# A change to a kernel

A Trainium2 kernel in raw Bass. Each change is traced through the code before it is run; then its result is given, and at the end why.

## The inputs

From the reference program:

~~~python
kernel_name = 'mk_xattn_ffn_d2_seqx_r8_79aa1a'
~~~

The reference program's inputs, by name, type and shape:

~~~text
x: float32 [32, 128, 128]
ctx_1024: float32 [32, 128, 128]
mask_Bx1xSxS2_ik0: int32 [32, 1, 128, 128]
L0_xattn_Wqkv: float32 [384, 128]
L0_xattn_Wout: float32 [128, 128]
L0_xattn_b_out: float32 [128]
L0_xattn_Wgate: float32 [128, 128]
L0_xattn_b_gate: float32 [128]
L0_xattn_gamma: float32 [128]
L0_xattn_beta: float32 [128]
L0_ffn_wqkv: float32 [2, 128, 1536]
L0_ffn_q_scale: float32 [2, 64]
L0_ffn_k_scale: float32 [2, 64]
L0_ffn_wo: float32 [2, 512, 128]
L0_ffn_ln_g: float32 [2, 128]
L0_ffn_ln_b: float32 [2, 128]
L0_ffn_w1: float32 [2, 128, 682]
L0_ffn_b1: float32 [2, 682]
L0_ffn_w2: float32 [2, 341, 128]
L0_ffn_b2: float32 [2, 128]
L1_xattn_Wq: float32 [128, 128]
L1_xattn_bq: float32 [128]
L1_xattn_Wk: float32 [128, 128]
L1_xattn_bk: float32 [128]
L1_xattn_Wv: float32 [128, 128]
L1_xattn_bv: float32 [128]
L1_xattn_Wo: float32 [128, 128]
L1_xattn_bo: float32 [128]
L1_ffn_gate_w: float32 [128, 8]
L1_ffn_gate_b: float32 [8]
L1_ffn_sw1: float32 [128, 128]
L1_ffn_sb1: float32 [128]
L1_ffn_sw2: float32 [128, 128]
L1_ffn_sb2: float32 [128]
L1_ffn_w1: float32 [8, 128, 128]
L1_ffn_b1: float32 [8, 128]
L1_ffn_w2: float32 [8, 128, 128]
L1_ffn_b2: float32 [8, 128]
~~~

## The kernel

This version passes the check below. Parts that the changes do not touch are left out, as marked.

~~~python
from contextlib import ExitStack
import concourse.bass as bass
import numpy as np
from concourse import mybir
F32 = mybir.dt.float32
BF16 = mybir.dt.bfloat16
I32 = mybir.dt.int32
U32 = mybir.dt.uint32
ALU = mybir.AluOpType
ACT = mybir.ActivationFunctionType
AX = mybir.AxisListType
P = 128
NSEQ = 32
PAIRS = NSEQ // 2
GROUP = 4
STEPS = NSEQ // GROUP // 2
NH, ND = 16, 8
WH, WD = 8, 64
SLOT = 64
LAYERS = 2
HID = 341
CHUNKS = [(0, 128), (128, 128), (256, HID - 256)]
EXPERTS = 8
EPS = 1e-5
MASKED = -1e9
CF = {}
# ... lines 27 to 31 left out
CF_COLS = _at
CB = {}
# ... lines 34 to 37 left out
CB_COLS = _at
def settle(eng, passed):
    eng.sem_inc(passed, 1)
class Chain:
    def __init__(self, eng, sem, step, per_step):
        self.eng, self.sem, self.base, self.per_step, self.n = eng, sem, step * per_step, per_step, 0
# ... lines 44 to 46 left out
    def wait(self):
        self.eng.wait_ge(self.sem, self.base + self.n)
    def end(self):
        assert self.n == self.per_step, (self.n, self.per_step)
def slot_head(slot):
    return 8 * (slot // 8) + 2 * (slot % 4) + slot % 8 // 4
def within(p, count):
    return not isinstance(p, int) or 0 <= p < count
# ... lines 55 to 57 left out
def run_steps(eng, step, count, ahead, behind):
    for it in range(-ahead, behind):
        step(it)
    with eng.Fori(behind, count - ahead) as it:
        step(it)
    for it in range(count - ahead, count + behind):
        step(it)
def narrow_stage(nc, g, first):
    tag = "n1_" if first else "n2_"
    with ExitStack() as ctx:
        def sb(name, shape, dt):
            return ctx.enter_context(nc.sbuf_tensor(tag + name, shape, dt))
        def ps(name, shape, dt):
            return ctx.enter_context(nc.psum_tensor(tag + name, shape, dt))
        used = []
        def sem(name):
            used.append(nc.alloc_semaphore(tag + name))
            return used[-1]
# ... lines 76 to 82 left out
        NORMS = 2 if first else 1
# ... lines 84 to 134 left out
        def heads(ap, n=4):
            return ap.unsqueeze(1).broadcast_to([P, n, P])
# ... lines 137 to 213 left out
            def row_max(p, c, u):
                dve.wait_ge(scores_ready, p * 4 + 2 * c + u + 1)
                dve.tensor_reduce(negmax[u][:, 8 * c:8 * c + 8], tile[u][:, :].rearrange("p (h k) -> p h k", h=8),
                                  AX.X, ALU.max, negate=True).then_inc(max_done, 1)
# ... lines 218 to 233 left out
            def divide(p, u, ch):
                dve.wait_ge(o_ready, p * 2 + u + 1)
                o = obank[u][:, :].rearrange("p (h r) -> p h r", r=32)
                ch.tag(dve.reciprocal(rsum[u][:, :], o[:, :, ND]))
                ch.wait()
                dve.tensor_tensor(att[u][:, :].rearrange("p (h r) -> p h r", r=ND), o[:, :, 0:ND],
                                  rsum[u][:, :].unsqueeze(2).broadcast_to([P, NH, ND]),
                                  ALU.mult).then_inc(att_ready, 1)
# ... lines 242 to 398 left out
        def _(act):
            if first:
                act.wait_ge(g["tables_loaded"], g["tables_count"])
            def step(it):
                norm, project, after = it + 2, it + 1, it - 1
                if within(it, PAIRS):
                    for u in range(2):
                        act.wait_ge(stackT_ready, it * 2 + u + 1)
                        act.activation(kT[u][:, :, :].rearrange("p h k -> p (h k)"),
                                       tile[u][:, 512:1024].bitcast(BF16), ACT.Copy).then_inc(kT_ready, 1)
                if within(project, PAIRS):
                    for u in range(2):
                        act.wait_ge(zT_ready, project * 2 + u + 1)
                        zT = front[u][:, 0:2 * P]
                        out = xT[u][:, :, :].rearrange("p s t -> p (s t)")
                        if first:
                            act.activation(out, zT, ACT.Identity, scale=g["cols"][:, 0:1],
                                           bias=g["cols"][:, 1:2]).then_inc(xT_ready, 1)
                        else:
                            act.activation(out, zT, ACT.Copy).then_inc(xT_ready, 1)
                    for u in range(2):
                        act.wait_ge(qkv_ready, project * 2 + u + 1)
                        wait_of(act, vaug_ready, project - 1, 2, u + 1)
                        act.activation(v_next[u][:, :], front[u][:, 2 * P:3 * P], ACT.Copy).then_inc(v_ready, 1)
                if within(norm, PAIRS) and not first:
                    wait_of(act, zT_ready, norm - 1, 2, 2)
                    for u in range(2):
                        act.activation(z_in[u][:, 1, :], ctx_all[:, 2 * norm + u, :], ACT.Copy).then_inc(ctx_ready, 1)
                if within(after, PAIRS):
                    for u in range(2):
                        act.wait_ge(attT_psum, after * 2 + u + 1)
                        act.activation(attT[u][:, :], obank[u][:, 0:P], ACT.Copy).then_inc(attT_ready, 1)
                    if first:
                        for u in range(2):
                            act.wait_ge(ao_ready, after * 2 + u + 1)
                            act.activation(aoT[u][:, :], obank[u][:, P:2 * P], ACT.Identity,
                                           bias=g["cols"][:, 2:3]).then_inc(aoT_ready, 1)
                        for u in range(2):
                            act.wait_ge(gate_psum, after * 2 + u + 1)
                            act.activation(gate[u][:, :], obank[u][:, 384:512], ACT.Tanh,
                                           scale=0.5).then_inc(gate_ready, 1)
                if within(it, PAIRS):
                    for c in range(2):
                        for u in range(2):
                            act.wait_ge(shifted_ready, it * 4 + 2 * c + u + 1)
                            act.activation(prob[u][:, 8 * c:8 * c + 8, :].rearrange("p h q -> p (h q)"),
                                           tile[u][:, :], ACT.Exp).then_inc(exp_done, 1)
                    for u in range(2):
                        act.wait_ge(pv_ready, it * 2 + u + 1)
                        act.activation(oT[u][:, :, :].rearrange("p g q -> p (g q)"), obank[u][:, :],
                                       ACT.Copy).then_inc(oT_ready, 1)
            run_steps(act, step, PAIRS, 2, 1)
        @block.tensor
        def _(pe):
# ... lines 453 to 482 left out
            def scores(p, u, c):
                if c == 0:
                    pe.wait_ge(qT_ready, p * 2 + u + 1)
                    pe.wait_ge(kT_ready, p * 2 + u + 1)
                else:
                    pe.wait_ge(max_done, p * 4 + u + 1)
                for half in range(2):
                    if not first:
                        pe.matmul(tile[u][:, 512 * half:512 * half + 512], identb,
                                  heads(g["neg_mask"][:, 2 * p + u, :]), start=True, stop=False,
                                  skip_group_check=True)
                for j in range(8):
                    slot = 4 * (j % 2) + j // 2
                    q, k = stack_pair(u, slot_head(8 * c + slot))
                    last = pe.matmul(tile[u][:, P * slot:P * (slot + 1)], q, k, start=first, stop=True,
                                     skip_group_check=True)
                last.then_inc(scores_ready, 1)
# ... lines 500 to 539 left out
            def transpose_attended(p, u):
                pe.wait_ge(att_ready, p * 2 + u + 1)
                pe.transpose(obank[u][:, 0:P], att[u][:, :], ident).then_inc(attT_psum, 1)
            def project_attended(p, u):
                pe.wait_ge(attT_ready, p * 2 + u + 1)
                if first:
                    pe.matmul(obank[u][:, 2 * P:3 * P], ones_row[0:1, :], g["row_n1"][0:1, 0:P],
                              start=True, stop=False)
                    pe.matmul(obank[u][:, 2 * P:3 * P], attT[u][:, :], wout, start=False, stop=True)
                    pe.matmul(obank[u][:, P:2 * P], wout, attT[u][:, :], start=True,
                              stop=True).then_inc(ao_ready, 1)
                else:
                    pe.matmul(obank[u][:, P:2 * P], ones_row[0:1, :], g["row_n2"][0:1, 3 * P:4 * P],
                              start=True, stop=False)
                    pe.matmul(obank[u][:, P:2 * P], attT[u][:, :], wout, start=False,
                              stop=True).then_inc(ao_ready, 1)
# ... lines 556 to 560 left out
            def step(it):
                project, after = it + 1, it - 1
                is_now, is_next, is_last = within(it, PAIRS), within(project, PAIRS), within(after, PAIRS)
                if is_now:
                    for u in range(2):
# ... lines 566 to 569 left out
                for u in range(2):
                    if is_last:
                        turn_back(after, u)
                    if is_now:
                        scores(it, u, 0)
                for u in range(2):
                    if is_next:
                        project_inputs(project, u)
                    if is_now:
                        scores(it, u, 1)
                if is_last:
                    for u in range(2):
                        transpose_attended(after, u)
                    for u in range(2):
                        project_attended(after, u)
                if is_last and first:
                    for u in range(2):
                        project_gate(after, u)
                if is_now:
                    for u in range(2):
                        pe.wait_ge(shift_ready, it * 2 + u + 1)
                        pe.transpose(tile[u][0:2 * NH, 0:64].bitcast(BF16),
                                     shift[u][:, :, :].rearrange("p t h -> p (t h)"), identb).then_inc(shiftT_psum, 1)
                    for u in range(2):
                        shifted_scores(it, u, 0)
                    for u in range(2):
                        shifted_scores(it, u, 1)
                        values(it, u, 0)
                    for u in range(2):
                        values(it, u, 1).then_inc(pv_ready, 1)
            run_steps(pe, step, PAIRS, 2, 1)
    nc.clear_and_free_semaphores(used)
    nc.all_engine_barrier()
def mask_stage(nc, g):
    N = 2 * GROUP
    with ExitStack() as ctx:
        row_max = ctx.enter_context(nc.sbuf_tensor("mk_row_max", [P, NSEQ], F32))
        mask = ctx.enter_context(nc.sbuf_tensor("mk_mask", [P, NSEQ, P], I32))
        turned = [ctx.enter_context(nc.psum_tensor(f"mk_turned{k}", [P, 512], F32)) for k in range(NSEQ // N)]
        mask_loaded = [ctx.enter_context(nc.semaphore(f"mk_mask_loaded{k}")) for k in range(NSEQ // N)]
        neg_mask_ready = ctx.enter_context(nc.semaphore("mk_neg_mask_ready"))
        row_max_ready = ctx.enter_context(nc.semaphore("mk_row_max_ready"))
        turned_ready = ctx.enter_context(nc.semaphore("mk_turned_ready"))
        block = ctx.enter_context(nc.Block())
        parts = [slice(N * k, N * (k + 1)) for k in range(NSEQ // N)]
        @block.sync
        def _(sp):
            for k, seqs in enumerate(parts):
                sp.dma_start(mask[:, seqs, :], g["d_mask"][seqs, 0, :, :].rearrange("b q k -> q b k")
                             ).then_inc(mask_loaded[k], 16)
        @block.vector
        def _(dve):
            for k, seqs in enumerate(parts):
                dve.wait_ge(mask_loaded[k], 16)
                dve.tensor_scalar(g["neg_mask"][:, seqs, :], mask[:, seqs, :], 0.0, MASKED, ALU.is_equal,
                                  ALU.mult).then_inc(neg_mask_ready, 1)
            for k, seqs in enumerate(parts):
                dve.wait_ge(neg_mask_ready, k + 1)
                dve.tensor_reduce(row_max[:, seqs], g["neg_mask"][:, seqs, :], AX.X, ALU.max).then_inc(
                    row_max_ready, 1)
            dve.wait_ge(row_max_ready, NSEQ // N)
            dve.tensor_scalar(g["q_scale"][:, :, 0], row_max[:, :], 0.0, float(ND) ** -0.5, ALU.is_equal, ALU.mult)
        @block.tensor
        def _(pe):
            for k, seqs in enumerate(parts):
                pe.wait_ge(neg_mask_ready, k + 1)
                for n in range(N):
                    last = pe.transpose(turned[k][:, :].bitcast(BF16)[:, n * P:(n + 1) * P],
                                        g["neg_mask"][:, N * k + n, :], g["cb"][:, CB["ident"]])
                last.then_inc(turned_ready, 1)
        @block.scalar
        def _(act):
            for k, seqs in enumerate(parts):
                act.wait_ge(turned_ready, k + 1)
                act.activation(g["neg_maskT"][:, seqs, :].rearrange("p n q -> p (n q)"),
                               turned[k][:, :].bitcast(BF16), ACT.Copy)
WIDE_SEMS = ["wqkv_loaded", "wo_loaded", "gain_loaded", "tables_ready", "dve_rot", "pool_norm", "zc_ready",
             "raw_ready", "square_ready", "norm2_ready", "half_turn_ready", "inv_norm_ready", "rot_ready",
             "scores_ready", "max_ready", "exp_done", "inv_sum_ready", "prob_ready", "probT_psum", "first_probT_ready",
             "second_probT_ready",
             "pv_ready", "out_ready", "z_done", "edge_ready", "zT_ready", "hT_ready", "qk_ready", "v_psum", "v_ready", "v_taken",
             "qkT_psum", "qkT_ready", "attT_ready"]
def wide_stage(nc, g, layer, s):
    with ExitStack() as ctx:
        def sb(name, shape, dt):
            return ctx.enter_context(nc.sbuf_tensor("w_" + name, shape, dt))
        def ps(name, shape, dt):
            return ctx.enter_context(nc.psum_tensor("w_" + name, shape, dt))
        z_all, cf, cb = g["z"], g["cf"], g["cb"]
        ident, identb = cf[:, CF["ident"]], cb[:, CB["ident"]]
        band = cb[:, CB["band"]]
        IN = WH * WD
        wqkv = sb("wqkv", [P, 3 * IN], F32)
        wo = sb("wo", [P, 4, P], F32)
        qk_gain = sb("qk_gain", [P, 2, WD], F32)
        rot_c = sb("rot_c", [P, 2, WD], F32)
        rot_s = sb("rot_s", [P, 2, WD], F32)
        zc = [sb(f"zc{u}", [P, P], F32) for u in range(2)]
        hT = [sb(f"hT{u}", [P, P], F32) for u in range(2)]
        square = [sb(f"square{u}", [P, 2 * IN], F32) for u in range(2)]
        raw = [sb(f"raw{u}", [P, 2 * IN], F32) for u in range(2)]
        rot = [sb(f"rot{u}", [P, 2 * IN], F32) for u in range(2)]
        half_turn = [sb(f"half_turn{u}", [P, 2 * IN], F32) for u in range(2)]
        norm2 = [sb(f"norm2{u}", [P, 2 * WH], F32) for u in range(2)]
        clipped = [sb(f"clipped{u}", [P, 2 * WH], F32) for u in range(2)]
        inv_norm = [sb(f"inv_norm{u}", [P, 2 * WH], F32) for u in range(2)]
        qkT = [sb(f"qkT{u}", [P, WH, P], F32) for u in range(2)]
        v_next = [sb(f"v_next{u}", [P, IN], F32) for u in range(2)]
        value = [sb(f"value{u}", [P, WH, WD], F32) for u in range(2)]
        negmax = [sb(f"negmax{u}", [P, WH], F32) for u in range(2)]
        prob = [sb(f"prob{u}", [P, WH, P], F32) for u in range(2)]
        probT = [sb(f"probT{u}", [P, WH, P], F32) for u in range(2)]
        row_sum = [sb(f"row_sum{u}", [P, WH], F32) for u in range(2)]
        inv_sum = [sb(f"inv_sum{u}", [P, WH], F32) for u in range(2)]
        attT = [sb(f"attT{u}", [P, 4, P], F32) for u in range(2)]
        qk_bank = ps("qk_bank", [P, 2 * IN], F32)
        v_bank = ps("v_bank", [P, IN], F32)
        tile = [ps(f"tile{u}", [P, 1024], F32) for u in range(2)]
        obank = ps("obank", [P, 512], F32)
        block = ctx.enter_context(nc.Block())
        n0 = layer * PAIRS
        def wait(eng, name, p, per_step, k):
            if not isinstance(p, int) or p >= 0:
                eng.wait_ge(s[name], (n0 + p) * per_step + k)
        @block.sync
        def _(sp):
            one = bass.ds(layer, 1)
            sp.dma_start(wqkv[:, :], g["d_wqkv"][one, :, :].rearrange("a p n -> p (a n)")).then_inc(
                s["wqkv_loaded"], 16)
            sp.dma_start(wo[:, :, :], g["d_wo"][one, :, :].rearrange("a (c p) n -> p (a c) n", p=P)).then_inc(
                s["wo_loaded"], 16)
            for k, name in enumerate(("d_qs", "d_ks")):
                sp.dma_start(qk_gain[:, k, :], g[name][one, :].broadcast_to([P, WD])).then_inc(s["gain_loaded"], 16)
        @block.vector
        def _(dve):
            for u in range(2):
                dve.memset(hT[u][WD:P, 0:1], 0.0).then_inc(s["edge_ready"], 1)
            dve.wait_ge(s["gain_loaded"], 32 * layer + 32)
            gain = qk_gain[:, :, :].rearrange("p a (t r) -> p a t r", t=2)
            dve.tensor_tensor(rot_c[:, :, :], qk_gain[:, :, :],
                              cf[:, CF["xpos_c"]].rearrange("p (a r) -> p a r", a=2), ALU.mult)
            dve.tensor_tensor(rot_s[:, :, :].rearrange("p a (t r) -> p a t r", t=2), gain[:, :, ::-1, :],
                              cf[:, CF["xpos_s"]].rearrange("p (a t r) -> p a t r", a=2, t=2),
                              ALU.mult).then_inc(s["tables_ready"], 1)
            dve.wait_ge(s["tables_ready"], layer + 1)
            settle(dve, g["passed"])
            def norms_and_cosines(p, u, ch):
                wait(dve, "raw_ready", p, 2, u + 1)
                wait(dve, "qkT_psum", p - 1, 2, u + 1)
                for a in range(2):
                    by_head = lambda buf: buf[u][:, a * IN:(a + 1) * IN].rearrange("p (h r) -> p h r", h=WH)
                    last = dve.tensor_tensor(by_head(rot), by_head(raw),
                                             rot_c[:, a, :].unsqueeze(1).broadcast_to([P, WH, WD]), ALU.mult)
                ch.tag(last)
            def squared_norms(p, u):
                wait(dve, "square_ready", p, 2, u + 1)
                dve.tensor_reduce(norm2[u][:, :], square[u][:, :].rearrange("p (h r) -> p h r", r=WD), AX.X,
                                  ALU.add).then_inc(s["norm2_ready"], 1)
            def add_sines(p, u, ch):
                wait(dve, "half_turn_ready", p, 2, u + 1)
                ch.wait()
                ch.tag(dve.tensor_tensor(rot[u][:, :], rot[u][:, :], half_turn[u][:, :], ALU.add))
            def normalise(p, u, ch):
                ch.wait()
                wait(dve, "inv_norm_ready", p, 2, u + 1)
                by_head = rot[u][:, :].rearrange("p (h r) -> p h r", r=WD)
                dve.tensor_tensor(by_head, by_head, inv_norm[u][:, :].unsqueeze(2).broadcast_to([P, 2 * WH, WD]),
                                  ALU.mult).then_inc(s["rot_ready"], 1)
            def row_max(p, u):
                wait(dve, "scores_ready", p, 2, u + 1)
                dve.tensor_reduce(negmax[u][:, :], tile[u][:, :].rearrange("p (h k) -> p h k", h=WH), AX.X,
                                  ALU.max, negate=True).then_inc(s["max_ready"], 1)
            def divide(p, u):
                for half in range(2):
                    slots = slice(4 * half, 4 * half + 4)
                    wait(dve, "exp_done", p, 4, 2 * u + half + 1)
                    dve.reciprocal(inv_sum[u][:, slots], row_sum[u][:, slots]).then_inc(s["inv_sum_ready"], 1)
                    wait(dve, "inv_sum_ready", p, 4, 2 * u + half + 1)
                    dve.tensor_tensor(prob[u][:, slots, :], prob[u][:, slots, :],
                                      inv_sum[u][:, slots].unsqueeze(2).broadcast_to([P, 4, P]),
                                      ALU.mult).then_inc(s["prob_ready"], 1)
            def take_first_probT(p):
                wait(dve, "probT_psum", p, 2, 1)
                dve.tensor_copy(probT[0][:, :, :].rearrange("p h q -> p (h q)"), tile[0][:, :]).then_inc(
                    s["first_probT_ready"], 1)
            def add_to_z(p, u):
                wait(dve, "out_ready", p, 2, u + 1)
                zb = z_all[:, 2 * p + u, :]
                dve.tensor_tensor(zb, zb, obank[:, 0:P], ALU.add).then_inc(s["z_done"], 1)
            def step(it):
                project, after = it + 1, it - 1
                is_now, is_next, is_last = within(it, PAIRS), within(project, PAIRS), within(after, PAIRS)
                if is_next:
                    ch = Chain(dve, s["dve_rot"], n0 + project, 4)
                    norms_and_cosines(project, 0, ch)
                    squared_norms(project, 0)
                    add_sines(project, 0, ch)
                if is_now:
                    row_max(it, 0)
                    divide(it, 0)
                if is_next:
                    normalise(project, 0, ch)
                if is_now:
                    row_max(it, 1)
                if is_last:
                    add_to_z(after, 0)
                if is_next:
                    norms_and_cosines(project, 1, ch)
                    squared_norms(project, 1)
                if is_now:
                    divide(it, 1)
                    take_first_probT(it)
                if is_last:
                    add_to_z(after, 1)
                if is_next:
                    add_sines(project, 1, ch)
                    normalise(project, 1, ch)
                    ch.end()
            run_steps(dve, step, PAIRS, 1, 1)
        @block.gpsimd
        def _(pool):
            pool.wait_ge(s["tables_ready"], layer + 1)
            settle(pool, g["passed"])
            def half_turns(p, u):
                wait(pool, "raw_ready", p, 2, u + 1)
                for a in range(2):
                    for t in range(2):
                        half = lambda buf, t: buf[u][:, a * IN:(a + 1) * IN].rearrange(
                            "p (h t r) -> p h t r", h=WH, t=2)[:, :, t, :]
                        table = rot_s[:, a, t * WD // 2:(t + 1) * WD // 2].unsqueeze(1).broadcast_to(
                            [P, WH, WD // 2])
                        last = pool.tensor_tensor(half(half_turn, t), half(raw, 1 - t), table, ALU.mult)
                last.then_inc(s["half_turn_ready"], 1)
            def take_values(p, u):
                wait(pool, "v_ready", p, 2, u + 1)
                wait(pool, "pv_ready", p - 1, 2, u + 1)
                settle(pool, g["passed"])
                pool.tensor_scalar(value[u][:, :, :].rearrange("p h r -> p (h r)"), v_next[u][:, :], 1.0, 0.0,
                                   ALU.mult, ALU.add).then_inc(s["v_taken"], 1)
            def inverse_norms(p, u, ch):
                wait(pool, "norm2_ready", p, 2, u + 1)
                settle(pool, g["passed"])
                ch.tag(pool.tensor_scalar(clipped[u][:, :], norm2[u][:, :], 1e-24, 1.0, ALU.max, ALU.mult))
                ch.wait()
                pool.tensor_tensor(inv_norm[u][:, :], clipped[u][:, :], g["minus_half"][:, 0:2 * WH],
                                   ALU.pow).then_inc(s["inv_norm_ready"], 1)
            def step(it):
                project = it + 1
                if within(project, PAIRS):
                    ch = Chain(pool, s["pool_norm"], n0 + project, 2)
                is_now, is_next = within(it, PAIRS), within(project, PAIRS)
                if is_next:
                    half_turns(project, 0)
                if is_now:
                    take_values(it, 0)
                if is_next:
                    inverse_norms(project, 0, ch)
                if is_next:
                    half_turns(project, 1)
                if is_now:
                    take_values(it, 1)
                if is_next:
                    inverse_norms(project, 1, ch)
                    ch.end()
            run_steps(pool, step, PAIRS, 1, 1)
        @block.scalar
        def _(act):
            act.wait_ge(s["edge_ready"], 2 * layer + 2)
            settle(act, g["passed"])
            def copy_z(p, u):
                act.activation(zc[u][:, :], z_all[:, 2 * p + u, :], ACT.Copy).then_inc(s["zc_ready"], 1)
            def shift_tokens(p, u):
                wait(act, "zT_ready", p, 1, 1)
                at = P * u
                act.activation(hT[u][0:WD, :], v_bank[0:WD, at:at + P], ACT.Copy)
                act.activation(hT[u][WD:P, 1:P], v_bank[WD:P, at:at + P - 1], ACT.Copy).then_inc(s["hT_ready"], 1)
            def take_qk(p, u):
                wait(act, "qk_ready", p, 2, u + 1)
                wait(act, "rot_ready", p - 1, 2, u + 1)
                act.activation(raw[u][:, :], qk_bank[:, :], ACT.Copy).then_inc(s["raw_ready"], 1)
                act.activation(square[u][:, :], qk_bank[:, :], ACT.Square).then_inc(s["square_ready"], 1)
            def take_v(p, u):
                wait(act, "v_psum", p, 2, u + 1)
                wait(act, "v_taken", p - 1, 2, u + 1)
                act.activation(v_next[u][:, :], v_bank[:, :], ACT.Copy).then_inc(s["v_ready"], 1)
            def take_qkT(p, u):
                wait(act, "qkT_psum", p, 2, u + 1)
                act.activation(qkT[u][:, :, :].rearrange("p h k -> p (h k)"), tile[u][:, :],
                               ACT.Copy).then_inc(s["qkT_ready"], 1)
            def exponentials(p, u, half):
                wait(act, "max_ready", p, 2, u + 1)
                for slot in range(4 * half, 4 * half + 4):
                    last = act.activation(prob[u][:, slot, :], tile[u][:, slot * P:(slot + 1) * P], ACT.Exp,
                                          bias=negmax[u][:, slot:slot + 1], accum_out=row_sum[u][:, slot:slot + 1])
                last.then_inc(s["exp_done"], 1)
            def take_second_probT(p):
                wait(act, "probT_psum", p, 2, 2)
                act.activation(probT[1][:, :, :].rearrange("p h q -> p (h q)"), tile[1][:, :], ACT.Copy).then_inc(
                    s["second_probT_ready"], 1)
            def take_attT(p, u):
                wait(act, "pv_ready", p, 2, u + 1)
                act.activation(attT[u][:, :, :].rearrange("p c q -> p (c q)"), obank[:, :],
                               ACT.Copy).then_inc(s["attT_ready"], 1)
            def step(it):
                project, after = it + 1, it - 1
                is_now, is_next, is_last = within(it, PAIRS), within(project, PAIRS), within(after, PAIRS)
                if is_next:
                    for u in range(2):
                        shift_tokens(project, u)
                if is_now:
                    take_qkT(it, 0)
                if is_next:
                    take_qk(project, 0)
                if is_now:
                    take_qkT(it, 1)
                if is_next:
                    take_v(project, 0)
                if is_last:
                    take_attT(after, 0)
                if is_now:
                    exponentials(it, 0, 0)
                    exponentials(it, 0, 1)
                if is_next:
                    take_qk(project, 1)
                if is_now:
                    exponentials(it, 1, 0)
                if is_last:
                    take_attT(after, 1)
                if is_now:
                    exponentials(it, 1, 1)
                if is_next:
                    take_v(project, 1)
                if is_now:
                    take_second_probT(it)
                if within(it + 2, PAIRS):
                    for u in range(2):
                        copy_z(it + 2, u)
            run_steps(act, step, PAIRS, 2, 1)
        @block.tensor
        def _(pe):
            pe.wait_ge(s["wqkv_loaded"], 16 * layer + 16)
            pe.wait_ge(s["wo_loaded"], 16 * layer + 16)
            settle(pe, g["passed"])
            def transpose_z(p):
                wait(pe, "v_ready", p - 1, 2, 2)
                for u in range(2):
                    wait(pe, "zc_ready", p, 2, u + 1)
                    last = pe.transpose(v_bank[:, u * P:(u + 1) * P], zc[u][:, :], ident)
                last.then_inc(s["zT_ready"], 1)
            def project_qkv(p, u):
                wait(pe, "hT_ready", p, 2, 2)
                if u == 0:
                    wait(pe, "square_ready", p - 1, 2, 2)
                else:
                    wait(pe, "square_ready", p, 2, 1)
                    wait(pe, "v_ready", p, 2, 1)
                for half in range(2):
                    last = pe.matmul(qk_bank[:, 512 * half:512 * half + 512], hT[u][:, :],
                                     wqkv[:, IN * half:IN * (half + 1)], start=True, stop=True)
                last.then_inc(s["qk_ready"], 1)
                pe.matmul(v_bank[:, :], hT[u][:, :], wqkv[:, 2 * IN:3 * IN], start=True,
                          stop=True).then_inc(s["v_psum"], 1)
            def transpose_qk(p, u):
                wait(pe, "rot_ready", p, 2, u + 1)
                wait(pe, ("first_probT_ready", "second_probT_ready")[u], p - 1, 1, 1)
                for j in range(WH):
                    last = pe.transpose(tile[u][:, j * P:(j + 1) * P], rot[u][:, j * P:(j + 1) * P], ident)
                last.then_inc(s["qkT_psum"], 1)
            def scores(p, u):
                wait(pe, "qkT_ready", p, 2, u + 1)
                for half in range(2):
                    bank = tile[u][:, 512 * half:512 * half + 512]
                    pe.matmul(bank, identb, band.unsqueeze(1).broadcast_to([P, 4, P]), start=True, stop=False,
                              skip_group_check=True)
                for j in range(8):
                    slot = 4 * (j % 2) + j // 2
                    h = slot_head(slot)
                    rows = slice(WD * (h % 2), WD * (h % 2) + WD)
                    last = pe.matmul(tile[u][:, P * slot:P * (slot + 1)], qkT[u][rows, h // 2, :],
                                     qkT[u][rows, WH // 2 + h // 2, :], start=False, stop=True,
                                     skip_group_check=True)
                last.then_inc(s["scores_ready"], 1)
            def transpose_prob(p, u):
                for slot in range(WH):
                    if slot % 4 == 0:
                        wait(pe, "prob_ready", p, 4, 2 * u + slot // 4 + 1)
                    last = pe.transpose(tile[u][:, slot * P:(slot + 1) * P], prob[u][:, slot, :], ident)
                last.then_inc(s["probT_psum"], 1)
            def times_values(p, u):
                wait(pe, ("first_probT_ready", "second_probT_ready")[u], p, 1, 1)
                wait(pe, "v_taken", p, 2, u + 1)
                if u == 0:
                    wait(pe, "z_done", p - 1, 2, 2)
                else:
                    wait(pe, "z_done", p, 2, 1)
                for h in range(WH):
                    row, at = WD * (h % 2), P * (h // 2)
                    last = pe.matmul(obank[row:row + WD, at:at + P], value[u][:, h, :],
                                     probT[u][:, 4 * (h % 2) + h // 2, :], start=True, stop=True)
                last.then_inc(s["pv_ready"], 1)
            def project_attended(p, u):
                wait(pe, "attT_ready", p, 2, u + 1)
                for c in range(4):
                    last = pe.matmul(obank[:, 0:P], attT[u][:, c, :], wo[:, c, :], start=(c == 0), stop=(c == 3))
                last.then_inc(s["out_ready"], 1)
            def step(it):
                project, after = it + 1, it - 1
                is_now, is_next, is_last = within(it, PAIRS), within(project, PAIRS), within(after, PAIRS)
                if is_next:
                    transpose_z(project)
                if is_now:
                    transpose_qk(it, 0)
                if is_next:
                    project_qkv(project, 0)
                if is_now:
                    transpose_qk(it, 1)
                if is_last:
                    times_values(after, 0)
                if is_now:
                    scores(it, 0)
                if is_next:
                    project_qkv(project, 1)
                if is_now:
                    scores(it, 1)
                if is_last:
                    project_attended(after, 0)
                    times_values(after, 1)
                if is_now:
                    transpose_prob(it, 0)
                if is_last:
                    project_attended(after, 1)
                if is_now:
                    transpose_prob(it, 1)
            run_steps(pe, step, PAIRS, 1, 1)
GLU_SEMS = ["before_first", "before_rest", "w1_loaded", "w2_loaded", "b1_loaded", "ln_loaded", "first_row_zero",
            "one_row", "dve_stats", "pool_var", "stats_ready", "rstd_ready", "hn_ready", "lin_ready", "gel_ready",
            "gated_ready", "y_ready", "z_done", "turn_ready", "hT_ready", "gate_ready"]
def glu_stage(nc, g, layer, s):
    with ExitStack() as ctx:
        def sb(name, shape, dt):
            return ctx.enter_context(nc.sbuf_tensor("m_" + name, shape, dt))
        def ps(name, shape, dt):
            return ctx.enter_context(nc.psum_tensor("m_" + name, shape, dt))
        z_all, cf = g["z"], g["cf"]
        ident = cf[:, CF["ident"]]
        N = GROUP * P
        LAST = CHUNKS[2][1]
        w1 = sb("w1", [P, 2 * HID], F32)
        w2 = sb("w2", [P, 3, P], F32)
        b1 = sb("b1", [P, 2, 3], F32)
        ln = sb("ln", [P, 2], F32)
        before = sb("before", [P, NSEQ, WD], F32)
        stats = [sb(f"stats{u}", [P, GROUP, 2, 6], F32) for u in range(2)]
        mv = [sb(f"mv{u}", [P, GROUP, 2], F32) for u in range(2)]
        var_eps = [sb(f"var_eps{u}", [P, GROUP], F32) for u in range(2)]
        rstd = [sb(f"rstd{u}", [P, GROUP], F32) for u in range(2)]
        hn = [sb(f"hn{u}", [P, GROUP, P], F32) for u in range(2)]
        hT = [sb(f"hT{u}", [P, N], F32) for u in range(2)]
        gel = [sb(f"gel{i}", [P, N], F32) for i in range(2)]
        gated = [[sb(f"gated{u}{c}", [P, N], F32) for c in range(3)] for u in range(2)]
        turn = [ps(f"turn{u}", [P, N], F32) for u in range(2)]
        gate = [ps(f"gate{i}", [P, N], F32) for i in range(2)]
        lin = [ps(f"lin{i}", [P, N], F32) for i in range(2)]
        y = [ps(f"y{u}", [P, GROUP, P], F32) for u in range(2)]
        block = ctx.enter_context(nc.Block())
        n0 = layer * STEPS
        def wait(eng, name, p, per_step, k):
            if not isinstance(p, int) or p >= 0:
                eng.wait_ge(s[name], (n0 + p) * per_step + k)
        def chunk_before(eng, name, p, i):
            if not isinstance(p, int) or p > 0 or i >= 2:
                eng.wait_ge(s[name], (n0 + p) * 6 + i - 1)
        @block.sync
        def _(sp):
            one = bass.ds(layer, 1)
            first, rest = slice(0, 2 * GROUP), slice(2 * GROUP, NSEQ)
            sp.dma_start(before[1:P, first, :], z_all[0:P - 1, first, WD:P]).then_inc(s["before_first"], 16)
            for k, name in enumerate(("d_ln_g", "d_ln_b")):
                sp.dma_start(ln[:, k:k + 1], g[name][one, :].rearrange("a p -> p a")).then_inc(s["ln_loaded"], 16)
            sp.dma_start(w1[:, :], g["d_w1"][one, :, :].rearrange("a p n -> p (a n)")).then_inc(s["w1_loaded"], 16)
            sp.dma_start(before[1:P, rest, :], z_all[0:P - 1, rest, WD:P]).then_inc(s["before_rest"], 16)
            for c, (at, n) in enumerate(CHUNKS):
                for a in range(2):
                    sp.dma_start(b1[0:n, a, c:c + 1],
                                 g["d_b1"][one, a * HID + at:a * HID + at + n].rearrange("a p -> p a")).then_inc(
                        s["b1_loaded"], 16)
                sp.dma_start(w2[0:n, c, :], g["d_w2"][one, at:at + n, :].rearrange("a p n -> p (a n)")).then_inc(
                    s["w2_loaded"], 16)
            sp.dma_start(w2[LAST:LAST + 1, 2, :], g["d_b2"][one, :]).then_inc(s["w2_loaded"], 16)
        @block.vector
        def _(dve):
            dve.wait_ge(s["before_first"], 16 * layer + 16)
            dve.wait_ge(s["first_row_zero"], layer + 1)
            dve.wait_ge(s["one_row"], 2 * layer + 2)
            settle(dve, g["passed"])
            def norm_stats(p, u, ch):
                if isinstance(p, int) and p == 1 and u == 0:
                    dve.wait_ge(s["before_rest"], 16 * layer + 16)
                    settle(dve, g["passed"])
                for j in range(GROUP):
                    b = 2 * GROUP * p + (GROUP * u + j)
                    dve.bn_stats(stats[u][:, j, 0, :], z_all[:, b, 0:WD])
                    last = dve.bn_stats(stats[u][:, j, 1, :], before[:, b, :])
                ch.tag(last)
                ch.wait()
                settle(dve, g["passed"])
                for j in range(GROUP):
                    last = dve.bn_aggr(mv[u][:, j, :], stats[u][:, j, :, :].rearrange("p a b -> p (a b)"))
                last.then_inc(s["stats_ready"], 1)
            def normed(p, u):
                wait(dve, "rstd_ready", p, 2, u + 1)
                wait(dve, "turn_ready", p - 1, 2, u + 1)
                for j in range(GROUP):
                    b = 2 * GROUP * p + (GROUP * u + j)
                    dve.tensor_scalar(hn[u][:, j, 0:WD], z_all[:, b, 0:WD], mv[u][:, j, 0:1], rstd[u][:, j:j + 1],
                                      ALU.subtract, ALU.mult)
                    last = dve.tensor_scalar(hn[u][:, j, WD:P], before[:, b, :], mv[u][:, j, 0:1],
                                             rstd[u][:, j:j + 1], ALU.subtract, ALU.mult)
                last.then_inc(s["hn_ready"], 1)
            def take_hT(p, u):
                if isinstance(p, int) and p == 0 and u == 0:
                    dve.wait_ge(s["ln_loaded"], 32 * layer + 32)
                wait(dve, "turn_ready", p, 2, u + 1)
                wait(dve, "lin_ready", p - 1, 6, 3 * u + 3)
                dve.tensor_scalar(hT[u][:, :], turn[u][:, :], ln[:, 0:1], ln[:, 1:2], ALU.mult,
                                  ALU.add).then_inc(s["hT_ready"], 1)
            def gate_chunk(p, i):
                u, c, rows = i // 3, i % 3, CHUNKS[i % 3][1]
                if isinstance(p, int) and p == 0 and i == 0:
                    dve.wait_ge(s["b1_loaded"], 96 * layer + 96)
                wait(dve, "lin_ready", p, 6, i + 1)
                wait(dve, "gel_ready", p, 6, i + 1)
                wait(dve, "y_ready", p - 1, 2, u + 1)
                dve.scalar_tensor_tensor(out=gated[u][c][0:rows, :], in0=lin[i % 2][0:rows, :],
                                         scalar=b1[0:rows, 0, c:c + 1], in1=gel[i % 2][0:rows, :],
                                         op0=ALU.add, op1=ALU.mult).then_inc(s["gated_ready"], 1)
            def add_to_z(p, u):
                wait(dve, "y_ready", p, 2, u + 1)
                zs = z_all[:, bass.ds(2 * GROUP * p + GROUP * u, GROUP), :]
                dve.tensor_tensor(zs, zs, y[u][:, :, :], ALU.add).then_inc(s["z_done"], 1)
            def step(it):
                norm, after = it + 1, it - 1
                is_now, is_next, is_last = within(it, STEPS), within(norm, STEPS), within(after, STEPS)
                if is_now:
                    take_hT(it, 1)
                if is_next:
                    ch = Chain(dve, s["dve_stats"], n0 + norm, 2)
                    for u in range(2):
                        norm_stats(norm, u, ch)
                    ch.end()
                if is_now:
                    gate_chunk(it, 0)
                if is_last:
                    add_to_z(after, 1)
                if is_next:
                    normed(norm, 0)
                if is_now:
                    gate_chunk(it, 1)
                if is_next:
                    normed(norm, 1)
                if is_now:
                    gate_chunk(it, 2)
                    gate_chunk(it, 3)
                if is_next:
                    take_hT(norm, 0)
                if is_now:
                    gate_chunk(it, 4)
                    add_to_z(it, 0)
                    gate_chunk(it, 5)
            run_steps(dve, step, STEPS, 1, 1)
        @block.gpsimd
        def _(pool):
            pool.memset(before[0:1, :, :], 0.0).then_inc(s["first_row_zero"], 1)
            for u in range(2):
                pool.memset(gated[u][2][WD:P, :], 1.0).then_inc(s["one_row"], 1)
            with pool.Fori(0, STEPS) as it:
                n = n0 + it
                ch = Chain(pool, s["pool_var"], n, 2)
                for u in range(2):
                    pool.wait_ge(s["stats_ready"], n * 2 + u + 1)
                    settle(pool, g["passed"])
                    ch.tag(pool.tensor_scalar(var_eps[u][:, :], mv[u][:, :, 1], EPS, 1.0, ALU.add, ALU.mult))
                    ch.wait()
                    pool.tensor_tensor(rstd[u][:, :], var_eps[u][:, :], g["minus_half"][:, 0:GROUP],
                                       ALU.pow).then_inc(s["rstd_ready"], 1)
                ch.end()
        @block.scalar
        def _(act):
            act.wait_ge(s["b1_loaded"], 96 * layer + 96)
            settle(act, g["passed"])
            def step(it):
                for i in range(6):
                    c, rows = i % 3, CHUNKS[i % 3][1]
                    wait(act, "gate_ready", it, 6, i + 1)
                    chunk_before(act, "gated_ready", it, i)
                    act.activation(gel[i % 2][0:rows, :], gate[i % 2][0:rows, :], ACT.Gelu,
                                   bias=b1[0:rows, 1, c:c + 1]).then_inc(s["gel_ready"], 1)
            step(0)
            with act.Fori(1, STEPS) as it:
                step(it)
        @block.tensor
        def _(pe):
            def turn_tile(p, u):
                wait(pe, "hn_ready", p, 2, u + 1)
                wait(pe, "hT_ready", p - 1, 2, u + 1)
                for j in range(GROUP):
                    last = pe.transpose(turn[u][:, j * P:(j + 1) * P], hn[u][:, j, :], ident)
                last.then_inc(s["turn_ready"], 1)
            def project_chunk(p, i):
                u, c, (at, rows) = i // 3, i % 3, CHUNKS[i % 3]
                if isinstance(p, int) and p == 0 and i == 0:
                    pe.wait_ge(s["w1_loaded"], 16 * layer + 16)
                wait(pe, "hT_ready", p, 2, u + 1)
                chunk_before(pe, "gel_ready", p, i)
                pe.matmul(gate[i % 2][0:rows, :], w1[:, HID + at:HID + at + rows], hT[u][:, :], start=True,
                          stop=True).then_inc(s["gate_ready"], 1)
                chunk_before(pe, "gated_ready", p, i)
                pe.matmul(lin[i % 2][0:rows, :], w1[:, at:at + rows], hT[u][:, :], start=True,
                          stop=True).then_inc(s["lin_ready"], 1)
            def project_back(p, u):
                if isinstance(p, int) and p == 0 and u == 0:
                    pe.wait_ge(s["w2_loaded"], 64 * layer + 64)
                wait(pe, "gated_ready", p, 6, 3 * u + 3)
                wait(pe, "z_done", p - 1, 2, u + 1)
                for j in range(GROUP):
                    for c, (at, rows) in enumerate(CHUNKS):
                        rows = rows + 1 if c == 2 else rows
                        last = pe.matmul(y[u][:, j, :], gated[u][c][0:rows, j * P:(j + 1) * P], w2[0:rows, c, :],
                                         start=(c == 0), stop=(c == 2))
                last.then_inc(s["y_ready"], 1)
            def step(it):
                norm, after = it + 1, it - 1
                is_now, is_next, is_last = within(it, STEPS), within(norm, STEPS), within(after, STEPS)
                if is_now:
                    project_chunk(it, 0)
                if is_last:
                    project_back(after, 1)
                if is_now:
                    project_chunk(it, 1)
                    project_chunk(it, 2)
                    project_chunk(it, 3)
                if is_next:
                    turn_tile(norm, 0)
                    turn_tile(norm, 1)
                if is_now:
                    project_chunk(it, 4)
                    project_back(it, 0)
                    project_chunk(it, 5)
            run_steps(pe, step, STEPS, 1, 1)
def expert_stage(nc, g, out):
    with ExitStack() as ctx:
        def sb(name, shape, dt):
            return ctx.enter_context(nc.sbuf_tensor("x_" + name, shape, dt))
        def ps(name, shape, dt):
            return ctx.enter_context(nc.psum_tensor("x_" + name, shape, dt))
        def sem(name):
            return ctx.enter_context(nc.semaphore("x_" + name))
        x_all, z_all, cf = g["x"], g["z"], g["cf"]
        ident, iota = cf[:, CF["ident"]], cf[:, CF["iota"]]
        N = GROUP * P
        E, ALL = EXPERTS, EXPERTS + 1
        TILES = NSEQ // GROUP
        HALF = NSEQ // 2
        LAG = 2
# ... lines 1234 to 1325 left out
        def _(pool):
            pool.memset(weight[:, :, E:ALL], 1.0).then_inc(shared_one, 1)
        @block.sync
        def _(sp):
            with sp.Fori(0, TILES) as t:
                sp.wait_ge(y_used, t * ALL + ALL + 3)
                of = bass.ds(GROUP * t, GROUP)
                sp.dma_start(out[of, :, :].rearrange("b t d -> t b d"), x_all[:, of, :]).then_inc(stored, 16)
            sp.wait_ge(stored, 16 * TILES)
        @block.scalar
        def _(act):
            for half in range(2):
                for i in range(TILES // 2 * half, TILES // 2 * (half + 1)):
                    act.wait_ge(turn_ready, i + 1)
                    act.activation(zT_all[:, GROUP * i:GROUP * (i + 1), :].rearrange("p n t -> p (n t)"),
                                   turn[i % 2][:, :], ACT.Copy).then_inc(zT_ready, 1)
            for half in range(2):
                act.wait_ge(less_ready, half + 1)
                act.activation(raised[half][:, :, :], less[half][:, :, :], ACT.Exp).then_inc(raised_ready, 1)
            for i in range(TILES):
                act.wait_ge(weightT_psum, i + 1)
                act.activation(weightT_all[:, GROUP * i:GROUP * (i + 1), :].rearrange("p n t -> p (n t)"),
                               turn[i % 2][0:ALL, :], ACT.Copy).then_inc(weightT_all_ready, 1)
            act.wait_ge(weightT_all_ready, TILES)
            with act.Fori(0, TILES) as t:
                for e in range(ALL):
                    act.wait_ge(hid_ready, t * ALL + e + 1)
                    act.activation(hg[e % 3][:, :], hid[e % 3][:, :], ACT.Gelu,
                                   bias=b1[:, e:e + 1]).then_inc(hg_ready, 1)
                    if e == 4:
                        act.activation(weightT[:, :, :], weightT_all[:, bass.ds(GROUP * t, GROUP), :],
                                       ACT.Copy).then_inc(weightT_ready, 1)
        @block.tensor
        def _(pe):
            def route(i):
                half = i // (TILES // 2)
                pe.wait_ge(zT_ready, i + 1)
                for n in range(GROUP * i, GROUP * (i + 1)):
                    at = E * (n - HALF * half)
                    last = pe.matmul(y[half][:, at // P, at % P:at % P + E], zT_all[:, n, :], g["e_gate_w"][:, :],
                                     start=True, stop=True)
                if i % (TILES // 2) == TILES // 2 - 1:
                    last.then_inc(logits_ready, 1)
            for i in range(TILES):
                if i >= 2:
                    pe.wait_ge(zT_ready, i - 1)
                for j in range(GROUP):
                    last = pe.transpose(turn[i % 2][:, j * P:(j + 1) * P], z_all[:, GROUP * i + j, :], ident)
                last.then_inc(turn_ready, 1)
                if i:
                    route(i - 1)
            route(TILES - 1)
            for i in range(TILES):
                if i % (TILES // 2) == 0:
                    pe.wait_ge(weight_ready, i // (TILES // 2) + 1)
                    pe.wait_ge(shared_one, 1)
                if i >= 2:
                    pe.wait_ge(weightT_all_ready, i - 1)
                for j in range(GROUP):
                    last = pe.transpose(turn[i % 2][0:ALL, j * P:(j + 1) * P], weight[:, GROUP * i + j, :], ident)
                last.then_inc(weightT_psum, 1)
            def hidden(t, e):
                pe.matmul(hid[e % 3][:, :], w1[:, e, :], zT_all[:, bass.ds(GROUP * t, GROUP), :], start=True,
                          stop=True).then_inc(hid_ready, 1)
            def project(t, e):
                pe.wait_ge(hg_ready, t * ALL + e + 1)
                pe.wait_ge(y_used, t * ALL + e + 1)
                if e == E:
                    pe.wait_ge(weightT_ready, t + 1)
                for j in range(GROUP):
                    if e == E:
                        pe.matmul(y[e % 3][:, j, :], weightT[:, j, :], b2[:, :], start=True, stop=False)
                    last = pe.matmul(y[e % 3][:, j, :], hg[e % 3][:, j * P:(j + 1) * P], w2[:, e, :],
                                     start=(e < E), stop=True)
                last.then_inc(y_ready, 1)
            def step(t):
                for e in range(ALL):
                    if within(t, TILES):
                        hidden(t, e)
                    if e >= LAG:
                        if within(t, TILES):
                            project(t, e - LAG)
                    elif within(t - 1, TILES):
                        project(t - 1, ALL + e - LAG)
            run_steps(pe, step, TILES, 0, 1)
def program(nc, d, out):
    with ExitStack() as ctx:
        def sb(name, shape, dt=F32):
            return ctx.enter_context(nc.sbuf_tensor(name, shape, dt))
        def sem(name):
            return ctx.enter_context(nc.semaphore(name))
# ... lines 1417 to 1478 left out
def constants():
# ... lines 1480 to 1488 left out
    c, s = np.tile(np.concatenate([c, c], 1), (1, NH)), np.tile(np.concatenate([-s, s], 1), (1, NH))
# ... lines 1490 to 1516 left out
def kernel(**inputs):
# ... lines 1518 to 1530 left out
    d = {name: nc.dram_tensor(f"in_{name}", a.shape, mybir.dt.from_np(a.dtype), kind="ExternalInput").ap()
         for name, a in arrays.items()}
    out = nc.dram_tensor("out", (NSEQ, P, P), F32, kind="ExternalOutput").ap()
# ... lines 1534 to 1537 left out
~~~

## The check

Each version is built for the chip and then run in the instruction-level simulator with its race detector on. The run must end, and the outputs must be finite and agree with the reference within bounds. A version can fail by a data race, a semaphore race, a deadlock, NaN or inf, wrong values, a read of memory that it has not written, or a refusal by the build. The simulator fills memory that was never written with NaN and refuses most reads of bytes that still belong to an earlier tile.

## Change 1, to the kernel above

~~~diff
--- before.py
+++ after.py
@@ -766,13 +766,14 @@
                     add_sines(project, 0, ch)
                 if is_now:
                     row_max(it, 0)
-                    divide(it, 0)
-                if is_next:
-                    normalise(project, 0, ch)
-                if is_now:
-                    row_max(it, 1)
                 if is_last:
                     add_to_z(after, 0)
+                if is_now:
+                    divide(it, 0)
+                if is_next:
+                    normalise(project, 0, ch)
+                if is_now:
+                    row_max(it, 1)
                 if is_next:
                     norms_and_cosines(project, 1, ch)
                     squared_norms(project, 1)
@@ -876,6 +877,9 @@
                 if is_next:
                     for u in range(2):
                         shift_tokens(project, u)
+                if within(it + 2, PAIRS):
+                    for u in range(2):
+                        copy_z(it + 2, u)
                 if is_now:
                     take_qkT(it, 0)
                 if is_next:
@@ -901,9 +905,6 @@
                     take_v(project, 1)
                 if is_now:
                     take_second_probT(it)
-                if within(it + 2, PAIRS):
-                    for u in range(2):
-                        copy_z(it + 2, u)
             run_steps(act, step, PAIRS, 2, 1)
         @block.tensor
         def _(pe):
@@ -987,12 +988,13 @@
                     times_values(after, 0)
                 if is_now:
                     scores(it, 0)
+                if is_last:
+                    project_attended(after, 0)
                 if is_next:
                     project_qkv(project, 1)
                 if is_now:
                     scores(it, 1)
                 if is_last:
-                    project_attended(after, 0)
                     times_values(after, 1)
                 if is_now:
                     transpose_prob(it, 0)
~~~

### Trace

1. Hunks in order, all in `wide_stage`.
 - DVE `step`: `add_to_z(after, 0)` moves ahead of `divide(it, 0)`, `normalise(project, 0, ch)` and `row_max(it, 1)`. It touches `z_all`, `obank[:, 0:P]`, `out_ready`, `z_done`.
 - ACT `step`, two hunks: `copy_z(it + 2, u)` moves from the end to just after `shift_tokens`. It touches `zc[u]`, `z_all`, `zc_ready`.
 - PE `step`: `project_attended(after, 0)` moves ahead of `project_qkv(project, 1)` and `scores(it, 1)`. It touches `obank`, `attT[0]`, `wo`, `attT_ready`, `out_ready`.

2. Can DVE starve at the earlier `wait(dve, "out_ready", p, 2, u + 1)`? Take it=5, layer 0: after=4, so out_ready >= 9.
 - PE order is now transpose_z(6), transpose_qk(5,0), project_qkv(6,0), transpose_qk(5,1), times_values(4,0), scores(5,0), project_attended(4,0). The last needs attT_ready >= 9.
 - ACT reaches `take_attT(4,0)` after shift_tokens(6), copy_z(7), take_qkT(5,0), take_qk(6,0), take_qkT(5,1), take_v(6,0).
 - take_v(6,0) needs v_psum >= 13, from project_qkv(6,0), and v_taken >= 11, from Pool's take_values(5,0).
 - Pool needs raw_ready >= 13, given by take_qk(6,0), and pv_ready >= 9, given by times_values(4,0).
 - take_qkT(5,1) needs only transpose_qk(5,1), whose rot_ready 12 and second_probT_ready 5 come from the previous trip.
 
 Nothing here asks for divide(5,0), normalise(6,0), project_qkv(6,1) or scores(5,1). No cycle.

3. Does the rest of the trip move on? add_to_z(4,0) brings z_done to 9. ACT then runs exponentials(5,0,·) from max_ready 11, which row_max(5,0) signalled before add_to_z. DVE's divide(5,0) takes exp_done 21 and 22. PE's project_qkv(6,1) needs square_ready 13 and v_ready 13, both already issued on ACT ahead of take_attT. times_values(4,1) needs z_done >= 9. Every wait has a producer upstream.

4. Is `obank`, one 2 KiB bank, kept to one engine at a time? times_values(4,0) writes it and signals pv_ready 9; ACT copies it and signals attT_ready 9; PE overwrites columns 0:128 and signals out_ready 9; DVE adds and signals z_done 9; times_values(4,1) waits for that 9. The PE work placed between is on `qk_bank`, `v_bank`, `tile[0]` and `tile[1]`, other banks. By the Trainium skill's PSUM page a collision needs the same bank and quadrant, so this chain excludes one.

5. Does the early `copy_z` overwrite `zc[u]` while PE still reads it? At it=5, copy_z(7) replaces the data of pair 6. transpose_z(6) reads both `zc` and signals zT_ready 7 on its last transpose; shift_tokens(6) waits for 7 before copy_z(7). The Trainium skill's TensorE page says matmuls complete in program order, so both reads are over. At it=-2, copy_z(0) has no earlier reader; at it=-1, shift_tokens(0) waits zT_ready 1 before copy_z(1). The loop covers 1..13, last pair 15; trips 14 to 16 skip it. Total zc_ready is 32 per layer, as before.

6. Is the data of copy_z(7) settled? It reads sequences 14 and 15 of `z_all`; DVE at that time adds to sequences 8 and 9. Sequence 14 is added only after pair 7 has gone through zc, projection and scores. No overlap.

7. `zc_ready` used to imply that ACT had finished its whole previous trip. Did PE lean on that? transpose_z(6) has its own v_ready >= 12 for `v_bank`; project_qkv(6,0) has square_ready >= 12 for `qk_bank`; transpose_qk(5,1) has second_probT_ready for `tile[1]`; scores has qkT_ready; transpose_prob has prob_ready. Each resource carries a direct wait.

8. `out_ready` used to imply scores(it,1) and project_qkv(project,1). row_max(it,1) still waits scores_ready, and norms_and_cosines(project,1) waits raw_ready, so that implication was not used. `attT[0]` is next written after pv_ready of the following pair, behind project_attended on PE.

9. Edges: at it=-1 and 0 `is_last` is false, so the moved calls vanish. At it=16 only is_last work runs: times_values(15,0), project_attended(15,0), add_to_z(15,0), then u=1, a closed chain. The Chain count stays 4, since add_to_z does not tag. Each semaphore of the moved calls keeps its single producer and its order, z_done 0 before 1.

10. The riskiest new access is copy_z's write to `zc[u]`, closed by `wait(act, "zT_ready", p, 1, 1)` in shift_tokens. No fault was found on deadlock, banks or values; a pass is expected.

Verdict before the run: it passes the check (chance of passing: 94 in 100).

### Result

The version passed the check.

## Why change 1 passed

A near version read memory that it had not written, or went out of bounds:

~~~text
RuntimeError: Attempt to read data for sbuf tensor w_value1 (id: 109) accessed memory that's potentially conflicting with
  - n1_gate1 (line 69, 
~~~

From that version to this one:

~~~diff
--- before.py
+++ after.py
@@ -995,4 +995,5 @@
                 if is_now:
                     scores(it, 1)
+                if is_last:
                     times_values(after, 1)
                 if is_now:
~~~

The easiest place to break was the guard in the PE hunk. Moving `project_attended(after, 0)` out leaves `if is_last:` above a single call, `times_values(after, 1)`. In the near version that line is missing, so the call falls under `if is_now:` after `scores(it, 1)`.

At it=0, `is_now` is true and after=-1. The code's `wait` helper issues no wait for a negative Python int, so `times_values(-1, 1)` would not wait on `second_probT_ready`, `v_taken` or `z_done`. Its matmul reads `value[1][:, h, :]`, which Pool first writes in `take_values(0, 1)`, with nothing ordering that write first. The message names `w_value1`, with bytes potentially conflicting with `n1_gate1`, a `narrow_stage` tile. It is cut off and does not print the reading instruction, but this matmul in `times_values` is the only read of `value` in `wide_stage`.

The rule is in the code: a call on `after` must stand under `within(after, PAIRS)`. Here `if is_last:` keeps pair -1 out and still runs pair 15 at it=16, where `is_now` is false. The moved ACT and DVE calls rest on direct waits: `zT_ready` before `copy_z`, and the `obank` chain `pv_ready`, `attT_ready`, `out_ready`, `z_done`.

The trace in hindsight. The forecast was right. Step 9 covers what the near version broke: `is_last` is false at it=-1 and 0, and at it=16 only that work runs. Steps 2 to 5 close the moved waits and the `zc` reuse. Recounted for it=5: `out_ready` 9, `v_taken` 11, `raw_ready` 13, `rot_ready` 12, `exp_done` 21 and 22, `zT_ready` 7; `zc_ready` totals 32 per layer. The moved calls that step 9 says vanish are only the two under `is_last`: `copy_z(1)` and `copy_z(2)` still run at it=-1 and 0. Step 10 ranked the `copy_z` write as riskiest; the near run shows the PE guard mattered too. The pass settles the check's deadlock and race doubts for this order, and nothing about the chip. No step rests on left-out lines.

To carry over. When a call is moved out of a guarded group in a software-pipelined step, check at the first and last trips that each remaining call keeps its own guard, above all where the wait helper skips negative indices.
